# A change to a kernel

A Trainium2 kernel in Tile. Each change is traced through the code before it is run; then its result is given, and at the end why.

## The inputs

From the reference program:

~~~python
kernel_name = 'mk_conv_preact_d2_conv_nchw512_769f76'
~~~

The reference program's inputs, by name, type and shape:

~~~text
x: float32 [2, 512, 64, 64]
L0_conv_dw_w: float32 [512, 1, 3, 3]
L0_conv_dw_b: float32 [512]
L0_conv_ln_g: float32 [512]
L0_conv_ln_b: float32 [512]
L0_conv_off_w: float32 [512, 288]
L0_conv_off_b: float32 [288]
L0_conv_mask_w: float32 [512, 144]
L0_conv_mask_b: float32 [144]
L0_conv_in_w: float32 [512, 512]
L0_conv_in_b: float32 [512]
L0_conv_out_w: float32 [512, 512]
L0_conv_out_b: float32 [512]
L1_conv_Wq: float32 [64, 512]
L1_conv_Wk: float32 [64, 512]
L1_conv_Wv: float32 [512, 512]
L1_conv_align_w: float32 [64]
L1_conv_Wfc: float32 [512, 512]
L1_conv_bfc: float32 [512]
L1_conv_gamma: float32 [512]
L1_conv_beta: float32 [512]
~~~

## The kernel

This version passes the check below. Parts that the changes do not touch are left out, as marked.

~~~python
from collections import deque
from contextlib import ExitStack
import concourse.bass as bass
import concourse.tile as tile
from concourse import mybir
from concourse.masks import make_identity
from concourse._compat import with_exitstack
F32 = mybir.dt.float32
I32 = mybir.dt.int32
AF = mybir.ActivationFunctionType
ALU = mybir.AluOpType
AX = mybir.AxisListType
PSUM = bass.MemoryType.PSUM
DRAM = bass.MemoryType.DRAM
P = 128
NB = 2
C = 512
KB = C // P
H = W = 64
S = H * W
WP = W + 2
NPOS = WP * WP
XPL = 4420
G = 16
CG = C // G
NP = 9
GP = G * NP
CH = 512
NCH = S // CH
ROWS = CH // W
NT = S // P
NQ = NPOS // P
QLAST = NQ * P
CORNERS = (0, 1, WP, WP + 1)
DQ = 64
RND = 12582912.0
EPS = 1e-5
@with_exitstack
def general_path(ctx: ExitStack, tc: tile.TileContext, t_in: dict, out: bass.AP):
# ... lines 40 to 42 left out
    const = ctx.enter_context(tc.tile_pool(name="const", bufs=1))
    dram = ctx.enter_context(tc.tile_pool(name="dram", bufs=1, space=DRAM))
    tables = [dram.tile([NPOS * G, 4 * CG], F32, name=f"table{n}") for n in range(NB)]
    x1_d = [dram.tile([NCH, P, KB, CH], F32, name=f"x1_{n}") for n in range(NB)]
    c0_d = dram.tile([NCH, P, KB, CH], F32, name="c0")
    def load(name, shape, src=None, pool=const):
        t = pool.tile(shape, F32, name=f"{name}_sb")
        nc.sync.dma_start(t, t_in[name] if src is None else src)
        return t
    def load_w(name, cols, pool):
        return load(name, [P, KB, cols], t_in[name].rearrange("(kb p) m -> p kb m", p=P), pool)
    gmat = load("gmat", [P, P])
    ident = const.tile([P, P], F32, name="ident")
    make_identity(nc, ident)
    eps = const.tile([P, 1], F32, name="eps")
    nc.vector.memset(eps, EPS)
    stats2 = [const.tile([P, KB, NCH, 6], F32, name=f"stats2_{n}") for n in range(NB)]
    def group_norm(mv, k, small, psum):
        p1 = psum.tile([P, CH], F32, tag="st", name="gn_p1")
        nc.tensor.matmul(p1[:, : 2 * k], gmat, mv.rearrange("p k s -> p (k s)"), start=True, stop=True)
        gm = small.tile([P, k, 2], F32, name=f"gn_gm{k}")
        nc.vector.tensor_copy(gm.rearrange("p k s -> p (k s)"), p1[:, : 2 * k])
        d = small.tile([P, k], F32, name=f"gn_d{k}")
        nc.vector.tensor_sub(d, mv[:, :, 0], gm[:, :, 0])
        nc.vector.tensor_mul(d, d, d)
        p2 = psum.tile([P, CH], F32, tag="st", name="gn_p2")
        nc.tensor.matmul(p2[:, :k], gmat, d, start=True, stop=True)
        var = small.tile([P, k], F32, name=f"gn_var{k}")
        nc.vector.tensor_add(var, gm[:, :, 1], p2[:, :k])
        nc.scalar.activation(var, var, AF.Sqrt, bias=eps)
        sc = small.tile([P, k], F32, name=f"gn_sc{k}")
        nc.vector.reciprocal(sc, var)
        bi = small.tile([P, k], F32, name=f"gn_bi{k}")
        nc.vector.scalar_tensor_tensor(bi, gm[:, :, 0], -1.0, sc, ALU.mult, ALU.mult)
        return sc, bi
    with ExitStack() as l0:
        wp = l0.enter_context(tc.tile_pool(name="l0w", bufs=1))
        big = l0.enter_context(tc.tile_pool(name="l0big", bufs=4))
        cv = l0.enter_context(tc.tile_pool(name="l0conv", bufs=2))
        gp = l0.enter_context(tc.tile_pool(name="l0gather", bufs=4))
        sm = l0.enter_context(tc.tile_pool(name="l0small", bufs=2))
        ps = l0.enter_context(tc.tile_pool(name="l0ps", bufs=2, space=PSUM))
        xp = wp.tile([P, KB, XPL], F32, name="xp")
        for kb in range(KB):
# ... lines 87 to 90 left out
        in_w = load_w("L0_conv_in_w", C, wp)
# ... lines 92 to 104 left out
        ones = wp.tile([P, P], F32, name="ones_c")
        nc.vector.memset(ones, 1.0 / C)
        def build_table(n):
            for kb in range(KB):
                raw = []
                st = sm.tile([P, 8, 6], F32, name="gn_st")
                for h in range(2):
                    t = big.tile([P, S // 2], F32, tag="big", name="xraw")
# ... lines 113 to 116 left out
                mv = sm.tile([P, 1, 2], F32, name="gn_mv")
# ... lines 118 to 128 left out
            if QLAST < NPOS:
                z = sm.tile([(NPOS - QLAST) * G, 4 * CG], F32, name="zeros")
                nc.vector.memset(z, 0.0)
                nc.sync.dma_start(rows[QLAST * G :, :], z)
            for k in range(NQ):
                quad = big.tile([P, G, 4, CG], F32, tag="big", name="quad")
                for j, d in enumerate(CORNERS):
                    pq = ps.tile([P, C], F32, tag="mm", bufs=4, name="pq")
# ... lines 137 to 152 left out
        def features(n, ch):
            a = cv.tile([P, KB, CH], F32, tag="conv", name="conv")
# ... lines 155 to 166 left out
            def mean_over_c(src):
                p = ps.tile([P, CH], F32, tag="st", name="p_mean")
                for kb in range(KB):
                    nc.tensor.matmul(p, ones, src[:, kb, :], start=(kb == 0), stop=(kb == KB - 1))
                return p
            mu = mean_over_c(a)
            nc.vector.tensor_sub(a, a, mu.unsqueeze(1).to_broadcast([P, KB, CH]))
            f = cv.tile([P, KB, CH], F32, tag="feat", name="feat")
# ... lines 175 to 177 left out
            rstd = sm.tile([P, CH], F32, name="rstd", bufs=1)
# ... lines 179 to 190 left out
        def sampling(n, t):
            f = feats[n, t // 4]
            cols = slice((t % 4) * P, (t % 4 + 1) * P)
            po = ps.tile([P, C], F32, tag="mm", bufs=4, name="po")
# ... lines 195 to 198 left out
            xy = sm.tile([P, 2 * GP], F32, name="xy")
# ... lines 200 to 203 left out
            m = sm.tile([P, G, NP], F32, name="m")
# ... lines 205 to 207 left out
            r = sm.tile([P, 2 * GP], F32, name="r")
# ... lines 209 to 211 left out
            pos = sm.tile([P, GP], F32, name="pos", bufs=1)
            nc.vector.scalar_tensor_tensor(pos, r[:, GP:], float(WP), r[:, :GP], ALU.mult, ALU.add)
            idx = sm.tile([P, GP], I32, name="idx")
            nc.vector.scalar_tensor_tensor(idx, pos, float(G), gidx, ALU.mult, ALU.add)
            yield
            sx = sm.tile([P, G], F32, name="sx")
# ... lines 218 to 224 left out
            wt = sm.tile([P, GP, 4], F32, name="wt")
            lo = sm.tile([P, GP], F32, name="lo", bufs=1)
            hi = sm.tile([P, GP], F32, name="hi", bufs=1)
# ... lines 228 to 235 left out
        urgent, lazy = deque(), deque()
        def step(queue):
            while queue:
                try:
                    next(queue[0])
                    return
                except StopIteration:
                    queue.popleft()
        def drain(queue):
            while queue:
                step(queue)
# ... lines 247 to 250 left out
        for n in range(NB):
            for t in range(NT):
                ch, sub = divmod(t, 4)
                if sub == 0:
                    res = big.tile([P, KB, CH], F32, tag="big", name="res")
                    nc.sync.dma_start(res, x_v[n, :, :, ch * CH : (ch + 1) * CH])
                    dT = big.tile([P, KB, CH], F32, tag="big", name="dT")
# ... lines 258 to 265 left out
                acc = sm.tile([P, G, CG], F32, name="acc")
                for g in range(G):
                    v = gp.tile([P, NP, 4 * CG], F32, name="v")
# ... lines 269 to 282 left out
                pt = ps.tile([P, KB, P], F32, tag="tr", name="p_tr")
# ... lines 284 to 286 left out
                if sub == 3:
                    for cb in range(KB):
                        py = ps.tile([P, C], F32, tag="mm", bufs=4, name="py")
# ... lines 290 to 304 left out
    with ExitStack() as l1:
        xc = l1.enter_context(tc.tile_pool(name="xc", bufs=10))
        bnp = l1.enter_context(tc.tile_pool(name="bnp", bufs=1))
        gamma = load("L1_conv_gamma", [P, KB], None, bnp)
        beta = load("L1_conv_beta", [P, KB], None, bnp)
        bst = bnp.tile([P, KB, NB * NCH, 6], F32, name="bst")
        last = []
        with ExitStack() as at:
            aw = at.enter_context(tc.tile_pool(name="l1w", bufs=1))
            kv = at.enter_context(tc.tile_pool(name="l1kv", bufs=1))
            wk2 = at.enter_context(tc.tile_pool(name="l1work", bufs=2))
            ps = at.enter_context(tc.tile_pool(name="l1ps", bufs=2, space=PSUM))
# ... lines 317 to 321 left out
            ones = aw.tile([P, P], F32, name="ones_k")
            nc.vector.memset(ones, 1.0)
            nmz = aw.tile([P, 4, DQ + 1], F32, name="nmz")
            nc.vector.memset(nmz, 0.0)
            wv = xc.tile([P, KB, C], F32, tag="xc", name="wv")
            nc.sync.dma_start(wv, t_in["L1_conv_Wv"].rearrange("(kb p) m -> p kb m", p=P))
            wc = aw.tile([P, KB, C], F32, name="wc")
            for cb in range(KB):
                pw = ps.tile([P, C], F32, tag="mm", name="pw")
# ... lines 331 to 336 left out
            for n in range(NB):
                mv = wk2.tile([P, KB, 2], F32, name="mv2")
# ... lines 339 to 341 left out
                kT = kv.tile([DQ + 1, S], F32, name="kT")
                nc.vector.memset(kT[DQ : DQ + 1, :], 1.0)
                vt = kv.tile([P, S // P, C], F32, name="vt")
                xs = []
                for ch in range(NCH):
                    xt = xc.tile([P, KB, CH], F32, tag="xc", name="xt")
# ... lines 348 to 354 left out
                    pk = ps.tile([P, CH], F32, tag="mm", name="pk")
# ... lines 356 to 360 left out
                    for sub in range(4):
                        pv = ps.tile([P, C], F32, tag="av", bufs=4, name="pv")
# ... lines 363 to 368 left out
                def queries(qb):
                    pq = ps.tile([P, CH], F32, tag="mm", name="pq")
# ... lines 371 to 374 left out
                    q = wk2.tile([DQ + 1, CH], F32, name="q")
                    nc.scalar.activation(q[:DQ, :], pq[:DQ, :], AF.Tanh)
                    nc.vector.tensor_scalar(q[:DQ, :], q[:DQ, :], al, None, ALU.mult)
                    mx = wk2.tile([P, 4, NCH], F32, name="mx")
                    for qi in range(4):
                        for j in range(NCH):
                            pm = ps.tile([P, CH], F32, tag="mm", name="pm")
# ... lines 382 to 387 left out
                    pn = ps.tile([P, CH], F32, tag="mm", name="pn")
# ... lines 389 to 393 left out
                for qb in range(NCH):
                    qn = queries(qb + 1) if qb + 1 < NCH else None
                    av = [ps.tile([P, CH], F32, tag="av", bufs=4, name=f"av{cb}") for cb in range(KB)]
                    tot = wk2.tile([P, CH], F32, name="tot", bufs=1)
                    def probs(kt):
                        pS = ps.tile([P, CH], F32, tag="st", name="pS")
                        nc.tensor.matmul(pS, kT[:, kt * P : (kt + 1) * P], q, start=True, stop=True)
                        e = wk2.tile([P, CH], F32, name="e", bufs=3)
                        nc.scalar.activation(e, pS, AF.Exp)
                        if kt == 0:
                            nc.vector.tensor_copy(tot, e)
                        else:
                            nc.vector.tensor_add(tot, tot, e)
                        return e
# ... lines 408 to 416 left out
                    pr = ps.tile([P, CH], F32, tag="mm", name="pr")
                    nc.tensor.matmul(pr, ones, tot, start=True, stop=True)
                    rin = wk2.tile([P, CH], F32, name="rin", bufs=1)
                    nc.vector.reciprocal(rin, pr)
                    ct = xc.tile([P, KB, CH], F32, tag="xc", name="ct")
                    for cb in range(KB):
                        nc.vector.tensor_mul(ct[:, cb, :], av[cb], rin)
                        pf = ps.tile([P, CH], F32, tag="mm", name="pf")
# ... lines 425 to 438 left out
        fin = l1.enter_context(tc.tile_pool(name="fin", bufs=4))
        bmv = bnp.tile([P, KB, 2], F32, name="bmv")
        for kb in range(KB):
            nc.vector.bn_aggr(bmv[:, kb, :], bst[:, kb, :, :].rearrange("p a b -> p (a b)"))
        bsc = bnp.tile([P, KB], F32, name="bsc")
# ... lines 444 to 446 left out
        bsh = bnp.tile([P, KB], F32, name="bsh")
        nc.vector.tensor_mul(bsh, bmv[:, :, 0], bsc)
        nc.vector.tensor_sub(bsh, beta, bsh)
        for n in reversed(range(NB)):
            for ch in range(NCH):
                xr = fin.tile([P, KB, CH], F32, name="xr")
                nc.sync.dma_start(xr, x1_d[n][ch])
                if n + 1 < NB:
                    ct = fin.tile([P, KB, CH], F32, name="cr")
# ... lines 456 to 465 left out
WIN = W + 4
PR, PC = 4, 8
SY, SX = PR + 4, PC + 4
SN = SY * SX
PX = W // PC
SEL0 = (PR - 1) * SX + PC - 1
NW = 25
NSEQ = NB * NCH
SUM_MAX = 1e20
SCORE_MAX = 40.0
@with_exitstack
def kernel_body(ctx: ExitStack, tc: tile.TileContext, t_in: dict, out: bass.AP):
    nc = tc.nc
    keep = ctx.enter_context(tc.tile_pool(name="keep", bufs=1))
    far = keep.tile([P, NSEQ], F32, name="far")
    sums = keep.tile([P, 2, 4 * G], F32, name="sums")
    nc.vector.memset(sums, 0.0)
    al = keep.tile([DQ, 2], F32, name="al_f")
# ... lines 484 to 487 left out
    with tc.tile_pool(name="flag", bufs=1) as fp, tc.tile_pool(name="flagps", bufs=1, space=PSUM) as fps:
        ident = fp.tile([P, P], F32, name="ident_f")
        make_identity(nc, ident)
        om1 = fp.tile([P, 1], F32, name="om1")
        nc.vector.tensor_reduce(om1, far, AX.X, ALU.max)
        nc.vector.tensor_scalar(om1, om1, 0.0, 2.0, ALU.is_gt, ALU.mult)
        sm1 = fp.tile([P, 1], F32, name="sm1")
# ... lines 495 to 497 left out
        pt = fps.tile([1, P], F32, name="pt_f")
        nc.tensor.transpose(pt, om1, ident)
        om2 = fp.tile([1, 1], F32, name="om2")
        nc.vector.tensor_reduce(om2, pt, AX.X, ALU.max)
        pa = fps.tile([1, 1], F32, name="pa_f")
        nc.tensor.matmul(pa, al[:, 1:2], al[:, 0:1], start=True, stop=True)
        nc.vector.tensor_max(om2, om2, pa)
        beyond = keep.tile([1, 1], I32, name="beyond")
# ... lines 506 to 511 left out
def window_path(ctx: ExitStack, tc: tile.TileContext, t_in: dict, out: bass.AP, far: bass.AP, sums: bass.AP):
# ... lines 513 to 515 left out
    const = ctx.enter_context(tc.tile_pool(name="wconst", bufs=1))
    dram = ctx.enter_context(tc.tile_pool(name="wdram", bufs=1, space=DRAM))
    x1_d = [dram.tile([NCH, P, KB, CH], F32, name=f"wx1_{n}") for n in range(NB)]
    c0_d = dram.tile([NCH, P, KB, CH], F32, name="wc0")
    wc_d = dram.tile([P, KB, C], F32, name="wvfc")
    v_d = [[dram.tile([P, 7, C // 2], F32, name=f"wv{n}_{k}") for k in range(S // P // 2)] for n in range(NB)]
    def load(name, shape, src=None, pool=const, **kw):
        t = pool.tile(shape, F32, name=f"{name}_sb", **kw)
        nc.sync.dma_start(t, t_in[name] if src is None else src)
        return t
    def load_w(name, cols, pool, **kw):
        return load(name, [P, KB, cols], t_in[name].rearrange("(kb p) m -> p kb m", p=P), pool, **kw)
    gmat = load("gmat", [P, P])
    ident = const.tile([P, P], F32, name="ident")
    make_identity(nc, ident)
    eps = const.tile([P, 1], F32, name="eps")
    nc.vector.memset(eps, EPS)
    stats2 = [const.tile([P, KB, NCH, 6], F32, name=f"stats2_{n}") for n in range(NB)]
    def group_norm_steps(mv, k, small, psum, result):
        p1 = psum.tile([P, CH], F32, tag="mm", name="gn_p1")
        nc.tensor.matmul(p1[:, : 2 * k], gmat, mv.rearrange("p k s -> p (k s)"), start=True, stop=True)
        yield
        gm = small.tile([P, k, 2], F32, name=f"gn_gm{k}")
        nc.vector.tensor_copy(gm.rearrange("p k s -> p (k s)"), p1[:, : 2 * k])
        d = small.tile([P, k], F32, name=f"gn_d{k}")
        nc.vector.tensor_sub(d, mv[:, :, 0], gm[:, :, 0])
        nc.vector.tensor_mul(d, d, d)
        yield
        p2 = psum.tile([P, CH], F32, tag="mm", name="gn_p2")
        nc.tensor.matmul(p2[:, :k], gmat, d, start=True, stop=True)
        yield
        var = small.tile([P, k], F32, name=f"gn_var{k}")
        nc.vector.tensor_add(var, gm[:, :, 1], p2[:, :k])
        nc.scalar.activation(var, var, AF.Sqrt, bias=eps)
        yield
        sc = small.tile([P, k], F32, name=f"gn_sc{k}")
        nc.vector.reciprocal(sc, var)
        bi = small.tile([P, k], F32, name=f"gn_bi{k}")
        nc.vector.scalar_tensor_tensor(bi, gm[:, :, 0], -1.0, sc, ALU.mult, ALU.mult)
        result += [sc, bi]
    def group_norm(mv, k, small, psum):
        result = []
        for _ in group_norm_steps(mv, k, small, psum, result):
            pass
        return result
    with ExitStack() as l0:
        wp = l0.enter_context(tc.tile_pool(name="w0w", bufs=1))
        io = l0.enter_context(tc.tile_pool(name="w0io", bufs=1))
        cv = l0.enter_context(tc.tile_pool(name="w0conv", bufs=1))
        sm = l0.enter_context(tc.tile_pool(name="w0small", bufs=1))
        ps = l0.enter_context(tc.tile_pool(name="w0ps", bufs=4, space=PSUM))
        xt_d = [dram.tile([WIN, WIN, C], F32, name=f"xt_{n}") for n in range(NB)]
        xn = wp.tile([P, KB, ROWS + 2, W], F32, name="xn")
        bt = wp.tile([P, G, 2 * PX, PR * PC], F32, name="bt")
        awT = wp.tile([P, G, P], F32, name="awT")
        img = [bt.rearrange("p g q d -> p (g q d)")[:, h * S : (h + 1) * S] for h in range(2)]
        img += [
            io.tile([P, PX, C], F32, tag="patch", name=f"img{h}", bufs=2).rearrange("p q c -> p (q c)") for h in range(2)
        ]
        for kb in range(KB):
            for h in range(2):
                eng = nc.sync if h else nc.scalar
                eng.dma_start(img[kb][:, h * (S // 2) : (h + 1) * (S // 2)], x_v[0, :, kb, h * (S // 2) : (h + 1) * (S // 2)])
        in_w = load_w("L0_conv_in_w", C, wp)
        in_b = load("L0_conv_in_b", [P, KB], t_in["L0_conv_in_b"].rearrange("(kb p) -> p kb", p=P), wp)
        dw_w = load("L0_conv_dw_w", [P, KB, 9], None, wp)
        dw_b = load("L0_conv_dw_b", [P, KB], None, wp)
        ln_g = load("L0_conv_ln_g", [P, KB], None, wp)
        ln_b = load("L0_conv_ln_b", [P, KB], None, wp)
        om_w = wp.tile([P, KB, 3, NP, G], F32, name="om_w_pg")
        om_b = wp.tile([P, 3, NP, G], F32, name="om_b_pg")
        om_w0 = cv.tile([P, KB, 3 * GP], F32, tag="feat", name="om_w_sb")
        nc.sync.dma_start(om_w0, t_in["om_w"].rearrange("(kb p) m -> p kb m", p=P))
        om_b0 = cv.tile([P, 3 * GP], F32, tag="dT", name="om_b_sb", bufs=2)
        nc.sync.dma_start(om_b0, t_in["om_b"].partition_broadcast(P))
        for kb in range(KB):
# ... lines 592 to 595 left out
        ones = wp.tile([P, P], F32, name="ones_c")
        nc.vector.memset(ones, 1.0 / C)
        id32 = wp.tile([P, 32], F32, name="id32")
# ... lines 599 to 601 left out
        sel = wp.tile([P, SEL0 + SN], F32, name="sel")
# ... lines 603 to 607 left out
        edge = io.tile([P, C], F32, tag="res", name="edge", bufs=4)
# ... lines 609 to 615 left out
        def image_stats(n):
            mv = sm.tile([P, KB, 2], F32, name="gn_mv")
            size = CH if n == 0 else CH // 2
            pieces, ahead = deque((kb, h) for kb in range(KB) for h in range(S // size)), deque()
            for kb in range(KB):
                st = sm.tile([P, 16, 6], F32, name="gn_st")
                for h in range(S // size):
                    if n == 0:
                        t = img[kb][:, h * size : (h + 1) * size]
                    else:
                        while len(ahead) < 3 and pieces:
                            k2, h2 = pieces.popleft()
                            ahead.append(io.tile([P, size], F32, name="xraw", bufs=3))
# ... lines 629 to 637 left out
            gn[n] = [sm.tile([P, KB], F32, name=f"gn_{k}{n}") for k in ("scale", "bias")]
            nc.vector.tensor_copy(gn[n][0], sc)
            nc.vector.tensor_copy(gn[n][1], bi)
        def project(i):
# ... lines 642 to 646 left out
            def read(kb):
                if i == 0:
                    raws.append(img[kb][:, lo * W : hi * W].rearrange("p (r c) -> p r c", c=W))
                else:
                    t = io.tile([P, ROWS + 2, W], F32, name="raw", bufs=3)
                    nc.sync.dma_start(t[:, : hi - lo, :].rearrange("p r c -> p (r c)"), x_v[n, :, kb, lo * W : hi * W])
                    raws.append(t[:, : hi - lo, :])
# ... lines 654 to 668 left out
            for t in range(ROWS // 2):
                pq = ps.tile([P, C], F32, tag="mm", name="pq")
# ... lines 671 to 676 left out
                xj = io.tile([P, C], F32, name="xj", bufs=2)
# ... lines 678 to 682 left out
        def features(i):
            a = cv.tile([P, KB, CH], F32, tag="conv", name="conv")
            def tap_of(kb, tap):
                dy, dx = tap // 3, tap % 3 - 1
                acc = a[:, kb, :].rearrange("p (r c) -> p r c", c=W)
                src = xn[:, kb, dy : dy + ROWS, max(dx, 0) : W + min(dx, 0)]
                return acc[:, :, max(-dx, 0) : W + min(-dx, 0)], src, dw_w[:, kb, tap : tap + 1]
# ... lines 690 to 693 left out
            for kb in range(KB):
# ... lines 695 to 699 left out
                if kb == 1:
                    tot = sm.tile([P, CH], F32, tag="tot", name="tot")
# ... lines 702 to 705 left out
            def mean_over_c(tot):
                p = ps.tile([P, CH], F32, tag="mm", name="p_mean")
                nc.tensor.matmul(p, ones, tot, start=True, stop=True)
                return p
# ... lines 710 to 712 left out
            f = cv.tile([P, KB, CH], F32, tag="feat", name="feat")
            for kb in range(KB):
                nc.scalar.activation(f[:, kb, :], a[:, kb, :], AF.Square)
                if kb == 1:
                    sq = sm.tile([P, CH], F32, tag="tot", name="sq")
# ... lines 718 to 722 left out
            rstd = sm.tile([P, CH], F32, tag="tot", name="rstd")
# ... lines 724 to 736 left out
        def weights(i):
            f = feats.pop(i)
            o = sm.tile([P, 3, NP, 4 * G], F32, name="o")
            aw = sm.tile([P, 5, 5, 4 * G], F32, name="aw")
            nc.gpsimd.memset(aw.rearrange("p y x q -> p (y x q)"), 0.0)
            for t in range(4):
                po = ps.tile([P, CH], F32, tag="mm", name="po")
# ... lines 744 to 757 left out
            tx = sm.tile([P, 2, 3, NP, 4 * G], F32, tag="tx", name="tx")
# ... lines 759 to 767 left out
            sx = sm.tile([P, 4 * G], F32, name="sx")
            nc.vector.tensor_reduce(sx, m.rearrange("p k q -> p q k"), AX.X, ALU.add)
            rs = sm.tile([P, 4 * G], F32, name="rs")
# ... lines 771 to 775 left out
            my = sm.tile([P, 3, NP, 4 * G], F32, name="my")
# ... lines 777 to 780 left out
            for k in (4, 0, 1, 2, 3, 5, 6, 7, 8):
                kx, ky = divmod(k, 3)
                dst = aw[:, ky : ky + 3, kx : kx + 3, :]
                pk = dst if k == 4 else sm.tile([P, 3, 3, 4 * G], F32, tag="pk", name="pk")
# ... lines 785 to 791 left out
            at = sm.tile([P, G, 4, 32], F32, tag="tx", name="at")
# ... lines 793 to 796 left out
            for b in range(4):
                pt = ps.tile([P, 4, P], F32, tag="mm", name="p_tr")
# ... lines 799 to 803 left out
        def fetch(i, s):
            if i >= NSEQ:
                return
            n, ch = divmod(i, NCH)
            t = io.tile([P, PX, C], F32, name="patch", bufs=2)
            for p in range(PX):
                nc.sync.dma_start(
                    t[:SN, p, :], xt_d[n][ch * ROWS + PR * s : ch * ROWS + PR * s + SY, PC * p : PC * p + SX, :]
                )
            patches[i, s] = t
        def sample(i):
            n, ch = divmod(i, NCH)
            at = [awT[32 * t : 32 * t + NW].rearrange("w g (c s r p) -> w c r g s p", c=2, s=2, r=PR) for t in range(4)]
            for d0 in range(0, PR * PC, 4):
                pb = ps.tile([P, 4, 2 * PX * G], F32, tag="big", bufs=2, name="pb")
# ... lines 819 to 828 left out
            def read(cb):
                res[cb] = io.tile([P, CH], F32, name="res", bufs=4)
                nc.sync.dma_start(res[cb], x_v[n, :, cb, ch * CH : (ch + 1) * CH])
            dT = cv.tile([P, KB, CH], F32, tag="dT", name="dT", bufs=2)
            for s in range(2):
                xp = patches.pop((i, s))
                for cb in range(KB):
                    pa = ps.tile([P, PX, 4, PR * PC], F32, tag="big", bufs=2, name="pa")
# ... lines 837 to 853 left out
            for cb in range(KB):
                py = ps.tile([P, CH], F32, tag="mm", name="py")
# ... lines 856 to 865 left out
        def run(*generators):
            for gen in generators:
                for _ in gen:
                    pass
        class Chain:
            def __init__(self, stage, i):
                self.steps = stage(i) if 0 <= i < NSEQ else iter(())
            def __call__(self, steps=1):
                for _ in range(steps):
                    next(self.steps, None)
            def rest(self):
                for _ in self.steps:
                    pass
        def period(y, v, m, w, f, g, p, more):
            p()
            y()
            v(4)
            f(4)
            y()
            for taps in (9, 7, 6, 6):
                m(2)
                w()
                more()
                f(taps)
                w()
                more()
            w()
            m()
            w()
            m()
            f()
            y()
            f()
            m()
            p()
            w(2)
            y(2)
            w()
            m()
            p()
            f()
            w(2)
            p()
            y(2)
            f()
            y()
            m()
            p()
            more()
            for k, steps in enumerate((1, 2, 2, 2)):
                p()
                w(steps)
                if k == 0:
                    f()
                p()
                more()
                if k < 3:
                    m()
                if k == 0:
                    f()
                if k == 2:
                    g()
            w()
        def value_weights():
            wv, wf = [cv.tile([P, KB, C], F32, tag="dT", name=name, bufs=2) for name in ("wv", "wf")]
            nc.sync.dma_start(wv, t_in["L1_conv_Wv"].rearrange("(kb p) m -> p kb m", p=P))
            nc.sync.dma_start(wf, t_in["wfcT"].rearrange("(kb p) m -> p kb m", p=P))
            for cb in range(KB):
                pw = ps.tile([P, C], F32, tag="mm", name="pw")
                for kb in range(KB):
                    nc.tensor.matmul(
                        pw, wv[:, kb, cb * P : (cb + 1) * P], wf[:, kb, :], start=(kb == 0), stop=(kb == KB - 1)
                    )
                t = io.tile([P, C], F32, tag="res", name="wc_part", bufs=4)
                nc.scalar.copy(t, pw)
                nc.sync.dma_start(wc_d[:, cb, :], t)
                yield
        def output_bias():
            pb = ps.tile([P, C], F32, tag="mm", name="p_bias")
            for cb in range(KB):
                for kb in range(KB):
                    nc.tensor.matmul(
                        pb[:, cb : cb + 1], out_w[:, kb, cb * P : (cb + 1) * P], in_b[:, kb : kb + 1],
                        start=(kb == 0), stop=(kb == KB - 1),
                    )
            nc.vector.tensor_add(out_b, out_b, pb[:, :KB])
            yield
# ... lines 953 to 957 left out
        fetch(0, 1)
        later, y, f = image_stats(1), Chain(sample, NSEQ), Chain(features, 2)
        with tc.manual_schedule():
            f()
            for i in range(NSEQ):
                if i == NCH - 3:
                    run(later)
                w, m, g = Chain(weights, i + 1), Chain(sample, i), Chain(features, i + 3)
                period(y, v, m, w, f, g, Chain(project, i + 3), lambda: next(later, None))
                y, v, f = m, w, g
            y.rest()
    with ExitStack() as l1, tc.manual_schedule():
        cp = l1.enter_context(tc.tile_pool(name="w1c", bufs=NCH))
        bnp = l1.enter_context(tc.tile_pool(name="w1bnp", bufs=1))
        bst = bnp.tile([P, KB, NB * NCH, 6], F32, name="bst")
        last, res = [], []
        HC = C // 2
        HQ = CH // 2
        NPAIR = S // P // 2
        with ExitStack() as at, ExitStack() as inner:
            aw = at.enter_context(tc.tile_pool(name="w1w", bufs=1))
            wk = at.enter_context(tc.tile_pool(name="w1work", bufs=2))
            iw = inner.enter_context(tc.tile_pool(name="w1in", bufs=1, side="right"))
            vw = inner.enter_context(tc.tile_pool(name="w1v", bufs=3, side="right"))
            vv = inner.enter_context(tc.tile_pool(name="w1vv", bufs=3, side="right"))
            ps = at.enter_context(tc.tile_pool(name="w1ps", bufs=1, space=PSUM))
            def bank(i, name):
                return ps.tile([P, CH], F32, tag=f"A{i}", name=name)
            class Bank:
                def tile(self, shape, dtype, tag, name):
                    return ps.tile(shape, dtype, tag="A1", name=name)
            wkq = iw.tile([P, 2, KB, 2, DQ], F32, name="wkq")
            al = iw.tile([P, 1], F32, name="al2")
            for h in range(2):
                nc.sync.dma_start(wkq[:, h, :, h, :], t_in["wkT"].rearrange("(kb p) m -> p kb m", p=P))
                nc.sync.dma_start(wkq[:, h, :, 1 - h, :], t_in["wqT"].rearrange("(kb p) m -> p kb m", p=P))
                nc.sync.dma_start(al[h * DQ : (h + 1) * DQ, :], t_in["L1_conv_align_w"])
            ones = iw.tile([P, P], F32, name="ones_k")
            nc.vector.memset(ones, 1.0)
            def chunk(n, ch):
                t = cp.tile([P, KB, CH], F32, tag="c", name="xt")
                (nc.scalar if n else nc.sync).dma_start(t, x1_d[n][ch])
                return t
            def load_pixels(n, i):
                pair = [chunk(n, 2 * i + h) for h in range(2)]
                return pair, [cp.tile([P, 2, 2, CH], F32, tag="c", name=name) for name in ("xsa", "xsb")]
            def sum_pixels(engine, pair, sums):
                (a1, a2), (sa, sb) = [x.rearrange("p (j r) q -> p j r q", j=2) for x in pair], sums
                engine.tensor_add(sa[:, 0], a2[:, 0], a2[:, 1])
                engine.tensor_sub(sa[:, 1], sa[:, 0], a1[:, 0])
                engine.tensor_sub(sb[:, 0], a1[:, 0], a2[:, 0])
                engine.tensor_sub(sb[:, 1], a1[:, 1], sa[:, 1])
            def value_output():
                t = wk.tile([P, KB, C], F32, tag="x", name="wc", bufs=1)
                nc.sync.dma_start(t, wc_d)
                return t
            def sum_value_output(wc):
                t = wk.tile([P, 2, 4, HC], F32, tag="tx", name="wcs", bufs=1)
                b = wc.rearrange("p (j r) (l c) -> p j r l c", j=2, l=2)
                nc.vector.tensor_sub(t[:, :, 0, :], b[:, 0, :, 1, :], b[:, 0, :, 0, :])
                nc.vector.tensor_sub(t[:, :, 1, :], b[:, 1, :, 1, :], t[:, :, 0, :])
                nc.vector.tensor_sub(t[:, :, 2, :], b[:, 1, :, 1, :], b[:, 0, :, 1, :])
                nc.vector.tensor_sub(t[:, :, 3, :], t[:, :, 1, :], b[:, 1, :, 0, :])
                return t
            def normalize(t, sc, bi):
                for kb in range(KB):
                    nc.scalar.activation(
                        t[:, kb, :], t[:, kb, :], AF.Identity, bias=bi[:, kb : kb + 1], scale=sc[:, kb : kb + 1]
                    )
            pixels = {0: load_pixels(0, 0)}
            wc = value_output()
            pixels[1] = load_pixels(0, 1)
            mv = bnp.tile([P, NB * KB, 2], F32, name="mv2")
            for k in range(NB * KB):
                nc.vector.bn_aggr(mv[:, k, :], stats2[k // KB][:, k % KB, :, :].rearrange("p a b -> p (a b)"))
            both = group_norm(mv, NB * KB, bnp, Bank())
            norms = [[t[:, n * KB : (n + 1) * KB] for t in both] for n in range(NB)]
            w7 = aw.tile([P, 2, 7, HC], F32, name="w7")
            bfc = load("L1_conv_bfc", [P, KB], None, aw)
            gamma = load("L1_conv_gamma", [P, KB], None, bnp)
            beta = load("L1_conv_beta", [P, KB], None, bnp)
            for x in pixels[0][0]:
                normalize(x, *norms[0])
            sum_pixels(nc.vector, *pixels[0])
            wcs = sum_value_output(wc)
            kq = iw.tile([P, NCH, CH], F32, name="kq")
            qs, tots, made, vs, v7s = {}, {}, {}, {}, {}
            def queries(qb):
                rows = slice(DQ * (1 - qb % 2), DQ * (2 - qb % 2))
                nc.vector.tensor_scalar(kq[rows, qb, :], kq[rows, qb, :], al[rows], None, ALU.mult)
                q = vw.tile([P, CH], F32, name="q", bufs=2)
                for h in range(2):
                    nc.vector.tensor_copy(q[h * DQ : (h + 1) * DQ, :], kq[rows, qb, :])
                qs[qb] = q
            def produce(qb, kp):
                pS = ps.tile([P, 2, CH], F32, tag="st", name="pS")
# ... lines 1054 to 1058 left out
                e = vw.tile([P, 4, HQ], F32, name="e")
                nc.scalar.activation(e.rearrange("p a q -> p (a q)"), pS.rearrange("p h q -> p (h q)"), AF.Exp)
                tt = vw.tile([P, 3, HQ], F32, name="tt")
                t3 = wk.tile([P, HQ], F32, name="t3", bufs=NPAIR + 2)
# ... lines 1063 to 1067 left out
                if kp == 0:
                    tots[qb] = vw.tile([P, CH], F32, name="tot", bufs=2)
# ... lines 1070 to 1074 left out
            def operands(b, tt):
                return (b(0), b(2), tt[:, 0, :], tt[:, 1, :], b(3), tt[:, 2, :])
            def values(n, i, t):
                cols = slice(t * P, (t + 1) * P)
                (x1, x2), (sa, sb) = pixels[i]
                products = (
                    (x1[:, 0:2], wc[:, 0:2, :HC]), (x1[:, 2:4], wc[:, 2:4, :HC]), (sa[:, 1], wcs[:, :, 1, :]),
                    (sa[:, 0], wcs[:, :, 0, :]), (sb[:, 1], wc[:, 2:4, HC:]), (sb[:, 0], wcs[:, :, 2, :]),
                    (x2[:, 2:4], wcs[:, :, 3, :]),
                )
                p = []
                for j, (a, b) in enumerate(products):
                    if j % 2 == 0:
                        pv = bank((4 * t + j // 2) % 6, "pv")
                    p.append(pv[:, (j % 2) * HC : (j % 2 + 1) * HC])
                    for r in range(2):
                        nc.tensor.matmul(p[j], a[:, r, cols], b[:, r, :], start=(r == 0), stop=(r == 1))
                v = vv.tile([P, 7, HC], F32, name="v")
                u = vw.tile([P, 4, HQ], F32, tag="e", name="u")
                nc.scalar.copy(u[:, 0, :], p[0])
                nc.vector.tensor_add(v[:, 0, :], u[:, 0, :], p[1])
                nc.vector.tensor_add(u[:, 1, :], u[:, 0, :], p[2])
                nc.vector.tensor_add(u[:, 2, :], u[:, 1, :], p[3])
                nc.vector.tensor_add(u[:, 3, :], u[:, 2, :], p[4])
                nc.vector.tensor_add(v[:, 5, :], u[:, 2, :], p[5])
                nc.vector.tensor_add(u[:, 1, :], u[:, 1, :], p[5])
                nc.vector.tensor_sub(v[:, 1, :], u[:, 1, :], p[6])
                nc.vector.tensor_add(v[:, 3, :], u[:, 3, :], v[:, 5, :])
                nc.vector.tensor_sub(v[:, 2, :], v[:, 3, :], v[:, 0, :])
                nc.vector.tensor_sub(v[:, 6, :], v[:, 0, :], u[:, 3, :])
                nc.vector.tensor_sub(v[:, 4, :], v[:, 1, :], v[:, 2, :])
                nc.sync.dma_start(v_d[n][4 * i + t], v)
            def output_weights(wf):
                nc.scalar.copy(w7[:, :, 0, :], wf[0][:, :, 0, :])
                nc.scalar.copy(w7[:, :, 1, :], wf[1][:, :, 0, :])
                nc.scalar.copy(w7[:, :, 5, :], wf[1][:, :, 1, :])
                nc.vector.tensor_sub(w7[:, :, 6, :], wf[0][:, :, 0, :], wf[0][:, :, 1, :])
                nc.vector.tensor_add(w7[:, :, 3, :], wf[0][:, :, 1, :], wf[1][:, :, 1, :])
                nc.vector.tensor_sub(w7[:, :, 2, :], w7[:, :, 3, :], w7[:, :, 0, :])
                nc.vector.tensor_sub(w7[:, :, 4, :], w7[:, :, 1, :], w7[:, :, 2, :])
            def load_values(n, kp, queue=nc.sync):
                v = vv.tile([P, 7, HC], F32, name="v")
                queue.dma_start(v[:, :6, :], v_d[n][kp][:, :6, :])
                return v
            def load_seventh(n, kp):
                v = wk.tile([P, HC], F32, name="v7", bufs=13)
                nc.sync.dma_start(v, v_d[n][kp][:, 6, :])
                return v
            for n in range(NB):
# ... lines 1124 to 1126 left out
                for j in range(2 if n == 0 else 0):
                    wf.append(vv.tile([P, 7, HC], F32, name="v")[:, :4, :].rearrange("p (r i) c -> p r i c", r=2))
# ... lines 1129 to 1132 left out
                for i in range(NCH // 2):
# ... lines 1134 to 1136 left out
                    pk = ps.tile([P, 2, CH], F32, tag="st", name="pk")
# ... lines 1138 to 1147 left out
                    for t in range(4):
                        values(n, i, t)
                        if wf and i == 0 and t == 0:
                            output_weights(wf)
                        if t in (0, 1) and i + 1 < NCH // 2:
                            normalize(pixels[i + 1][0][t], sc, bi)
                            if t:
                                sum_pixels(nc.gpsimd, *pixels[i + 1])
                        if i + 1 == NCH // 2 and t in (1, 2):
                            produce(0, t - 1)
                ready = [load_values(n, kp, nc.scalar) for kp in range(2)]
                rest = iter(())
                for qb in range(NCH):
                    acc = {}
                    for kp in range(NPAIR + 2):
                        if kp + 2 < NPAIR:
                            produce(qb, kp + 2)
                        if kp == NPAIR - 1:
                            pr = ps.tile([P, 2, CH], F32, tag="st", name="pr")[:, 0, :]
# ... lines 1167 to 1169 left out
                            tx = wk.tile([P, 2, 4, HQ], F32, tag="tx", name="tx", bufs=1)
# ... lines 1171 to 1174 left out
                            rin = wk.tile([P, CH], F32, name="rin", bufs=1)
# ... lines 1176 to 1179 left out
                        if kp == 2:
                            xq = wk.tile([P, KB, CH], F32, tag="x", name="xq", bufs=1)
# ... lines 1182 to 1207 left out
                    ct = cp.tile([P, KB, CH], F32, tag="c", name="ct")
                    u = wk.tile([P, 2, 2, HQ], F32, tag="u", name="u", bufs=1)
# ... lines 1210 to 1216 left out
                    if n + 1 == NB and qb + 1 == NCH:
                        inner.close()
                        rp = l1.enter_context(tc.tile_pool(name="w1res", bufs=NCH, side="right", reuse_waits="tile"))
                        for ch in range(NCH):
                            res.append(rp.tile([P, KB, CH], F32, tag="xr", name="xr"))
# ... lines 1222 to 1252 left out
                    def finish_chunk(qb=qb, ct=ct, p7=p7, rin=rin):
                        t = wk.tile([P, 2, 2, HQ], F32, tag="u", name="t7", bufs=1)
# ... lines 1255 to 1277 left out
        fin = l1.enter_context(tc.tile_pool(name="w1fin", bufs=3, reuse_waits="tile"))
        def fetch(ch):
            tiles = []
            for k, src in enumerate((c0_d, x1_d[0])):
                pool, tag = (fin, f"r{k}") if ch < 3 else ((cp, "c"), (rp, "xr"))[k]
                tiles.append(pool.tile([P, KB, CH], F32, tag=tag, name=f"r{k}"))
                nc.sync.dma_start(tiles[k], src[ch])
            return tiles
        ready = [fetch(ch) for ch in range(3)]
        bmv = bnp.tile([P, KB, 2], F32, name="bmv")
        for kb in range(KB):
            nc.vector.bn_aggr(bmv[:, kb, :], bst[:, kb, :, :].rearrange("p a b -> p (a b)"))
        bsc = bnp.tile([P, KB], F32, name="bsc")
# ... lines 1291 to 1293 left out
        bsh = bnp.tile([P, KB], F32, name="bsh")
# ... lines 1295 to 1332 left out
def kernel(**inputs):
# ... lines 1334 to 1337 left out
    for name, a in _arrays(inputs).items():
        arrays[f"in_{name}"] = a
        aps[name] = nc.dram_tensor(f"in_{name}", a.shape, mybir.dt.from_np(a.dtype), kind="ExternalInput").ap()
    out = nc.dram_tensor("out_0", (NB, C, H, W), F32, kind="ExternalOutput").ap()
# ... lines 1342 to 1346 left out
~~~

## The check

Each version is built for the chip and then run in the instruction-level simulator with its race detector on. The run must end, and the outputs must be finite and agree with the reference within bounds. A version can fail by a data race, a semaphore race, a deadlock, NaN or inf, wrong values, a read of memory that it has not written, or a refusal by the build. The simulator fills memory that was never written with NaN and refuses most reads of bytes that still belong to an earlier tile. Tile gives a tile its slot at its first write; tiles of one tag take their slots in the order in which the code first writes them, while other ready work may be reordered; a deadlock over slots is found when the kernel is built.

## Change 1, to the kernel above

~~~diff
--- before.py
+++ after.py
@@ -531,6 +531,7 @@
     eps = const.tile([P, 1], F32, name="eps")
     nc.vector.memset(eps, EPS)
     stats2 = [const.tile([P, KB, NCH, 6], F32, name=f"stats2_{n}") for n in range(NB)]
+    norm0 = []
     def group_norm_steps(mv, k, small, psum, result):
         p1 = psum.tile([P, CH], F32, tag="mm", name="gn_p1")
         nc.tensor.matmul(p1[:, : 2 * k], gmat, mv.rearrange("p k s -> p (k s)"), start=True, stop=True)
@@ -566,6 +567,7 @@
         ps = l0.enter_context(tc.tile_pool(name="w0ps", bufs=4, space=PSUM))
         xt_d = [dram.tile([WIN, WIN, C], F32, name=f"xt_{n}") for n in range(NB)]
         xn = wp.tile([P, KB, ROWS + 2, W], F32, name="xn")
+        in_w = wp.tile([P, KB, C], F32, name="in_w")
         bt = wp.tile([P, G, 2 * PX, PR * PC], F32, name="bt")
         awT = wp.tile([P, G, P], F32, name="awT")
         img = [bt.rearrange("p g q d -> p (g q d)")[:, h * S : (h + 1) * S] for h in range(2)]
@@ -576,7 +578,7 @@
             for h in range(2):
                 eng = nc.sync if h else nc.scalar
                 eng.dma_start(img[kb][:, h * (S // 2) : (h + 1) * (S // 2)], x_v[0, :, kb, h * (S // 2) : (h + 1) * (S // 2)])
-        in_w = load_w("L0_conv_in_w", C, wp)
+        nc.sync.dma_start(in_w, t_in["L0_conv_in_w"].rearrange("(kb p) m -> p kb m", p=P))
         in_b = load("L0_conv_in_b", [P, KB], t_in["L0_conv_in_b"].rearrange("(kb p) -> p kb", p=P), wp)
         dw_w = load("L0_conv_dw_w", [P, KB, 9], None, wp)
         dw_b = load("L0_conv_dw_b", [P, KB], None, wp)
@@ -926,6 +928,40 @@
                 if k == 2:
                     g()
             w()
+        def next_to_last(y, v, m, w):
+            y()
+            w(8)
+            v(4)
+            y(2)
+            for steps in (1, 1, 2, 1):
+                m(2)
+                w(steps)
+            m()
+            for k in range(4):
+                w(2)
+                m()
+                y((2, 2, 1, 0)[k])
+            w(2)
+            m(3)
+        def image_norm(n):
+            mv = const.tile([P, KB, 2], F32, name=f"mv2_{n}")
+            for k in range(KB):
+                nc.vector.bn_aggr(mv[:, k, :], stats2[n][:, k, :, :].rearrange("p a b -> p (a b)"))
+            yield
+            yield from group_norm_steps(mv, KB, const, ps, norm0)
+        def last_period(y, v, m, _):
+            norm = image_norm(0)
+            y()
+            v(4)
+            for steps in (2, 2, 2, 1):
+                m(2)
+                y(steps)
+                next(norm, None)
+            for _ in range(8):
+                m()
+                next(norm, None)
+            for _ in norm:
+                pass
         def value_weights():
             wv, wf = [cv.tile([P, KB, C], F32, tag="dT", name=name, bufs=2) for name in ("wv", "wf")]
             nc.sync.dma_start(wv, t_in["L1_conv_Wv"].rearrange("(kb p) m -> p kb m", p=P))
@@ -963,11 +999,15 @@
                 if i == NCH - 3:
                     run(later)
                 w, m, g = Chain(weights, i + 1), Chain(sample, i), Chain(features, i + 3)
+                if i + 2 >= NSEQ:
+                    (next_to_last if i + 1 < NSEQ else last_period)(y, v, m, w)
+                    y, v = m, w
+                    continue
                 period(y, v, m, w, f, g, Chain(project, i + 3), lambda: next(later, None))
                 y, v, f = m, w, g
             y.rest()
     with ExitStack() as l1, tc.manual_schedule():
-        cp = l1.enter_context(tc.tile_pool(name="w1c", bufs=NCH))
+        cp = l1.enter_context(tc.tile_pool(name="w1c", bufs=NCH, reuse_waits="tile"))
         bnp = l1.enter_context(tc.tile_pool(name="w1bnp", bufs=1))
         bst = bnp.tile([P, KB, NB * NCH, 6], F32, name="bst")
         last, res = [], []
@@ -977,7 +1017,7 @@
         with ExitStack() as at, ExitStack() as inner:
             aw = at.enter_context(tc.tile_pool(name="w1w", bufs=1))
             wk = at.enter_context(tc.tile_pool(name="w1work", bufs=2))
-            iw = inner.enter_context(tc.tile_pool(name="w1in", bufs=1, side="right"))
+            iw = inner.enter_context(tc.tile_pool(name="w1in", bufs=1, side="right", reuse_waits="tile"))
             vw = inner.enter_context(tc.tile_pool(name="w1v", bufs=3, side="right"))
             vv = inner.enter_context(tc.tile_pool(name="w1vv", bufs=3, side="right"))
             ps = at.enter_context(tc.tile_pool(name="w1ps", bufs=1, space=PSUM))
@@ -985,21 +1025,23 @@
                 return ps.tile([P, CH], F32, tag=f"A{i}", name=name)
             class Bank:
                 def tile(self, shape, dtype, tag, name):
-                    return ps.tile(shape, dtype, tag="A1", name=name)
+                    return ps.tile(shape, dtype, tag="A5", name=name)
             wkq = iw.tile([P, 2, KB, 2, DQ], F32, name="wkq")
             al = iw.tile([P, 1], F32, name="al2")
-            for h in range(2):
-                nc.sync.dma_start(wkq[:, h, :, h, :], t_in["wkT"].rearrange("(kb p) m -> p kb m", p=P))
-                nc.sync.dma_start(wkq[:, h, :, 1 - h, :], t_in["wqT"].rearrange("(kb p) m -> p kb m", p=P))
-                nc.sync.dma_start(al[h * DQ : (h + 1) * DQ, :], t_in["L1_conv_align_w"])
+            pixels = {}
+            def first_loads():
+                for h in range(2):
+                    nc.scalar.dma_start(wkq[:, h, :, h, :], t_in["wkT"].rearrange("(kb p) m -> p kb m", p=P))
+                    nc.scalar.dma_start(wkq[:, h, :, 1 - h, :], t_in["wqT"].rearrange("(kb p) m -> p kb m", p=P))
+                    nc.scalar.dma_start(al[h * DQ : (h + 1) * DQ, :], t_in["L1_conv_align_w"])
             ones = iw.tile([P, P], F32, name="ones_k")
             nc.vector.memset(ones, 1.0)
-            def chunk(n, ch):
+            def chunk(n, ch, queue):
                 t = cp.tile([P, KB, CH], F32, tag="c", name="xt")
-                (nc.scalar if n else nc.sync).dma_start(t, x1_d[n][ch])
+                queue.dma_start(t, x1_d[n][ch])
                 return t
             def load_pixels(n, i):
-                pair = [chunk(n, 2 * i + h) for h in range(2)]
+                pair = [chunk(n, 2 * i + h, nc.scalar if n or i == 0 else nc.sync) for h in range(2)]
                 return pair, [cp.tile([P, 2, 2, CH], F32, tag="c", name=name) for name in ("xsa", "xsb")]
             def sum_pixels(engine, pair, sums):
                 (a1, a2), (sa, sb) = [x.rearrange("p (j r) q -> p j r q", j=2) for x in pair], sums
@@ -1024,14 +1066,18 @@
                     nc.scalar.activation(
                         t[:, kb, :], t[:, kb, :], AF.Identity, bias=bi[:, kb : kb + 1], scale=sc[:, kb : kb + 1]
                     )
-            pixels = {0: load_pixels(0, 0)}
+            pixels[0] = load_pixels(0, 0)
+            first_loads()
             wc = value_output()
             pixels[1] = load_pixels(0, 1)
-            mv = bnp.tile([P, NB * KB, 2], F32, name="mv2")
-            for k in range(NB * KB):
-                nc.vector.bn_aggr(mv[:, k, :], stats2[k // KB][:, k % KB, :, :].rearrange("p a b -> p (a b)"))
-            both = group_norm(mv, NB * KB, bnp, Bank())
-            norms = [[t[:, n * KB : (n + 1) * KB] for t in both] for n in range(NB)]
+            def second_norm():
+                mv = bnp.tile([P, KB, 2], F32, name="mv2")
+                for k in range(KB):
+                    nc.vector.bn_aggr(mv[:, k, :], stats2[1][:, k, :, :].rearrange("p a b -> p (a b)"))
+                yield
+                yield from group_norm_steps(mv, KB, bnp, Bank(), norms[1])
+            norms = [norm0, []]
+            later = second_norm()
             w7 = aw.tile([P, 2, 7, HC], F32, name="w7")
             bfc = load("L1_conv_bfc", [P, KB], None, aw)
             gamma = load("L1_conv_gamma", [P, KB], None, bnp)
@@ -1149,6 +1195,9 @@
                         values(n, i, t)
                         if wf and i == 0 and t == 0:
                             output_weights(wf)
+                        if n == 0 and i == 0 and t:
+                            for _ in range(2 if t < 3 else 4):
+                                next(later, None)
                         if t in (0, 1) and i + 1 < NCH // 2:
                             normalize(pixels[i + 1][0][t], sc, bi)
                             if t:
~~~

### Trace

1. The hunks, in order.
- `norm0 = []`: a Python list for image 0's scale and bias.
- `in_w = wp.tile([P, KB, C], ...)` is declared early and its DMA stays in place; pool `w0w`, same shape.
- `next_to_last`, `image_norm`, `last_period`: new step orders; tiles `mv2_0` and `gn_*4` in `wconst`; PSUM tag "mm" of `w0ps`.
- The period loop: trips 14 and 15 use the new functions.
- `reuse_waits="tile"` on `w1c` and `w1in`.
- `Bank` tag "A1" becomes "A5".
- `wkq` and `al` loads move into `first_loads` on `nc.scalar`; the first pixel pair moves to `nc.scalar`.
- The joint norm over `NB * KB` is replaced by `norm0` and the generator `second_norm`.
- `next(later, None)` runs between `values` calls at n = 0, i = 0.

2. `in_w`. The size is 4 × 512 × 4 = 8192 bytes per partition, as before, with the same source pattern. The DMA precedes the later code that can use it. Only the name and declaration point differ.

3. Dropped chains. NSEQ = 16. At i = 14 the old call had f = features(16), g = features(17), p = project(17); `Chain` makes each `iter(())` because `0 <= i < NSEQ` fails. At i = 15, w = weights(16) is empty too. `more` is gone: `run(later)` exhausted `image_stats(1)` at i = NCH − 3 = 5. No instruction and no wait leaves with these calls.

4. Step counts. Does each live generator receive as many `next` calls as in `period`? The chains rotate as `y, v = m, w`, so weights(i+1) is w then v, and sample(i) is m then y.
- `period`, y: 1+1+1+2+2+1 = 8. v: 4.
- `period`, m: 4×2 = 8, then five singles = 13, then three in the last loop = 16.
- `period`, w: 8 in the taps loop, then 1+1+2+1+2 = 7 gives 15, then 1+2+2+2 = 7 gives 22, then 1 = 23.
- `next_to_last`: y = 1+2+(2+2+1+0) = 8; v = 4; m = 8+1+4+3 = 16; w = 8+(1+1+2+1)+8+2 = 23.
- `last_period`: y = 1+(2+2+2+1) = 8; v = 4; m = 8+8 = 16; `y.rest()` finishes sample(15).
All totals match, so no tail of a stage is dropped.

5. Order within those trips. `y()` comes first and `v(4)` precedes the first `m(2)` in all three functions, so the tail of weights(i) that fills `awT` is traced before sample(i) reads it. What is new in `next_to_last` is `w(8)` before `v(4)`: eight steps of weights(15) run before the last four of weights(14). Could they overwrite a one-slot tile in `w0small` that the tail still reads? weights(15) opens by allocating `o` and `aw`, and `nc.gpsimd.memset(aw...)`. By that time weights(14) has had 23 steps. The printed end of `weights` is `at = sm.tile(..., tag="tx")` followed by `for b in range(4)` with `p_tr` transposes; four trips fit `v(4)`, which places the making of `at` from `aw` ahead of the tail. The danger is then `tx = sm.tile(..., tag="tx")`, which shares one slot with `at`. If it were written within the first eight steps, its write would need the release of `at`(14), whose readers are traced later, and under `manual_schedule` that could close a cycle. `tx` stands after the loop `for t in range(4)` with `po`. In `period` the taps loop also has four trips with two `w()` each, which fits eight steps for that loop, with `tx` at step nine or later, after `v(4)`. The yields of `weights` are left out, so this is a fit of counts and not a proof.

6. `image_norm(0)`. `stats2[0]` has one entry per chunk of image 0; the writer is in lines left out of the layer-0 code. Chunks 0 to 7 finish sampling by trip 8, long before trip 15. The steps: one for `bn_aggr`, four yields in `group_norm_steps`, a sixth call for `sc`, `bi` and `result += [sc, bi]`. `last_period` gives 12 calls plus a draining loop, so `norm0` holds two `[P, 4]` tiles, as `norms[0]` did. They live in `wconst`, which outlasts `l0`. Growth is tens of bytes per tile.

7. PSUM "mm" with four slots in trip 15. `p1` is written at call 2 and read by `tensor_copy(gm..., p1...)` at call 3; in between come `m(2)` and `y(2)`. `p2` is written at call 4 and read at call 5, with one `m()` between. Would a fifth "mm" tile need `p1`'s slot before its reader? y can bring up to two `py` tiles and may hold one across a yield; early m steps print tag "big" (`pb`). That gives three or four live tiles, within `bufs=4`. The yields of `sample` are left out.

8. `second_norm` on tag "A5". `values` takes `bank((4 * t + j // 2) % 6)`: t = 0 uses A0 to A3, t = 1 uses 4, 5, 0, 1, t = 2 uses 2, 3, 4, 5, t = 3 uses 0 to 3.
- After t = 1, two steps: `bn_aggr`, then the matmul into `p1` in A5, traced after the readers `p[2]`, `p[3]` of that bank.
- `values(0, 0, 2)` then allocates `pv` in A5 for product j = 6, while the reader of `p1` is step three, traced only after t = 2.
This raises the question whether the one slot of A5 deadlocks.

9. Following it. The index at t = 2, j = 6 is (8 + 3) % 6 = 5, and `w1ps` has `bufs=1`. The matmul into `p[6]` is the first write of the new A5 tile and needs `p1` released, which needs `nc.vector.tensor_copy(gm..., p1[:, : 2 * k])`. That copy is traced after `values` returns, behind `nc.vector.tensor_sub(v[:, 1, :], u[:, 1, :], p[6])` on the same engine. The Trainium skill, "PSUM — Partial Sum Buffer", states that the VectorE queue is strict FIFO. If `tc.manual_schedule()` keeps trace order, as its name and the hand-made interleaving indicate, then the subtract waits for the matmul, the matmul for the slot, the slot for the copy, and the copy sits behind the subtract: a cycle.

10. Is the placement read correctly? The test is `n == 0 and i == 0 and t`, with `range(2 if t < 3 else 4)`. Call 1 stops at the `yield` after `bn_aggr`; call 2 enters `group_norm_steps`, runs the `p1` matmul and stops at its first `yield`. So `p1` is live across t = 2. After t = 2, calls 3 and 4 read `p1` and write `p2`; t = 3 avoids A5, and calls 5 and 6 finish. Only the `p1` crossing conflicts. It would dissolve only if the copy were hoisted ahead of the subtract: its inputs are ready early, and ordinary scheduling may reorder ready work, but this block is manually scheduled.

11. Remaining places. Plain fp32 DMAs from `nc.scalar` are legal, and `wkq` and `al` are loaded before the main loop reads them. `norms[1]` is filled by t = 3, before n = 1; the unpacking is in lines left out. `reuse_waits="tile"` is already accepted on `rp` and `fin`; what it relaxes against `l0`'s tiles is not traced here.

12. Weighing. The A5 cycle follows from printed lines alone, given trace order under the manual schedule, and a slot deadlock is met at build time, before any possible race from `reuse_waits`. The `w(8)` reorder is a lesser chance of the same failure. The forecast is a deadlock over the A5 slot, with a pass remaining possible if the copy can be moved forward.

Verdict before the run: it deadlocks (chance of passing: 17 in 100).

### Result

The version deadlocked.

~~~text
DeadlockException: Deadlock detected!
Tile pv_7405 (needed by I-7406, InstMatmult from kernel.py::1137) is waiting for a slot of tag 'A5' of pool 'w1ps' (bufs=1); all of that tag's slots are held by gn_p1_7380.
If the tiles on a line above must be live at the same time, raise bufs= for their tag or give some of them another tag.
  line 1391, in kernel: with tile.TileContext(nc) as tc:
~~~

## Trying a fix

Steps 8 to 10 found this fault: gn_p1_7380 is the p1 that second_norm writes after t = 1, and pv_7405 is the A5 bank of product j = 6 at t = 2, needed by I-7406 while bufs=1 leaves no other slot.

~~~diff
--- before.py
+++ after.py
@@ -1197,5 +1197,5 @@
                             output_weights(wf)
                         if n == 0 and i == 0 and t:
-                            for _ in range(2 if t < 3 else 4):
+                            for _ in range(1 if t < 3 else 4):
                                 next(later, None)
                         if t in (0, 1) and i + 1 < NCH // 2:
~~~

Now `bn_aggr` follows t = 1 and the `p1` matmul follows t = 2. Only t = 3, which uses A0 to A3, stands between `p1` and its reader; `p2` is written and read after t = 3. The counts 1 + 1 + 4 give exactly the six calls needed to fill `norms[1]`. The main remaining risk is a race hidden so far by the build failure, from `reuse_waits="tile"` or the moved loads. The layer-0 reordering is a smaller one. Chance of passing: 82 in 100.

The patched version passed the check.

The run confirms that no slot deadlock remains with 1, 1 and 4 calls, and none of the feared races appeared; the patched version was not run on a chip. The patch cures the fault for the check by moving `p1` past the A5 use at t = 2. It gives up some interleaving: the `p1` matmul moves behind t = 2, and calls 3 to 6 all come after t = 3, where change 1 had put calls 3 and 4 after t = 2. No hunk was tested alone.

## Why change 1 failed

The rule comes from the message: tiles that must be live together cannot share a tag with one slot. The original kernel ran `group_norm` whole on "A1" before any `values` call, so both PSUM tiles of the norm had been read before `bank` handed out that tag.

On a chip. The build stops while the instructions are being ordered, so no program exists and nothing reaches a chip.

The trace in hindsight. The message bears out step 8, which placed `p1` across t = 2, and step 9, which decided the case with (8 + 3) % 6 = 5. The totals of step 4 recount to y 8, v 4, m 16, w 23. Step 5 is wrong that `y()` comes first in all three functions: `period` opens with `p()`. The order of `v(4)` before `m(2)` holds in all three, and the verdict does not rest on the slip.

Steps 9 and 10 assumed that `tc.manual_schedule()` keeps trace order; the deadlock agrees with that, since the copy was not moved ahead to free the slot. Steps 5 and 7 rested on left-out yields of `weights` and `sample`, steps 6 and 11 on left-out lines. The patched version keeps `w(8)`, `image_norm(0)` on "mm" and both new `reuse_waits="tile"`, so those doubts are closed for the check.

To carry over. When a generator is stepped between calls under `tc.manual_schedule()` and shares a `bufs=1` PSUM tag with those calls, count the `next` calls against its yields. Check that each tile it writes is read before the next call that allocates that tag. With more slots the same count applies to the tiles that are live together; the message names the other ways out, a larger `bufs` or another tag.
